# A change to a kernel

A Trainium2 kernel in raw Bass. Each change is traced through the code before it is run; then its result is given, and at the end why.

## The inputs

From the reference program:

~~~python
kernel_name = 'mk_adaln_ffn_d2_seqx_r4_d20c35'
~~~

The reference program's inputs, by name, type and shape:

~~~text
x: float32 [8, 256, 1024]
itok_B_3_7: int32 [8]
itok_B_6_15: int32 [8]
L0_cond_A: float32 [8, 1024, 16]
L0_cond_B: float32 [8, 16, 1024]
L0_ffn_W: float32 [1024, 1024]
L0_ffn_b: float32 [1024]
L0_ffn_A: float32 [1024, 32]
L0_ffn_Bmat: float32 [32, 1024]
L0_ffn_LiMEs: float32 [8, 32]
L1_cond_base_weight: float32 [1024, 1024]
L1_cond_base_bias: float32 [1024]
L1_cond_lora_A_w: float32 [32, 16, 1024]
L1_cond_lora_B_w: float32 [32, 1024, 16]
L1_ffn_weight: int8 [1024, 1024]
L1_ffn_weight_scale: float32 [1024, 1]
~~~

## The kernel

This version passes the check below. Parts that the changes do not touch are left out, as marked.

~~~python
import concourse.bass as bass
from concourse import mybir
from contextlib import ExitStack
F32 = mybir.dt.float32
F32R = mybir.dt.float32r
BF16 = mybir.dt.bfloat16
I8 = mybir.dt.int8
I32 = mybir.dt.int32
ALU = mybir.AluOpType
ACT = mybir.ActivationFunctionType
AX = mybir.AxisListType
P = 128
NB = 8
D = 1024
KC = D // P
HALF = D // 2
KH = KC // 2
RK = 16
NA0, NA1 = 8, 32
RZ = 32
NE = 8
NT = 2 * NB
NM = RZ + NE
# ... lines 24 to 30 stand in the diff
TINY = 2.0 ** -126
KB = 1024
def ffn_kernel(nc, x, ids, A0, B0, W0, early, kept, RT, b0, Bmat, Wb, bb, A1, B1, W8, out):
    ctx = ExitStack()
    with ctx:
        def sem(name):
            return ctx.enter_context(nc.semaphore(name))
# ... lines 38 to 40 left out
        at = lambda name, kb, shape, dt=F32: nc.alloc_sbuf_tensor_at(name, shape, dt, offset=base + int(kb * KB))
        wb_hi = at("wb_hi", 0, [P, KC, D], F32R)
        wb_lo = at("wb_lo", 32, [P, KC, D], F32R)
        w8_t = at("w8_t", 64, [P, KC, D], BF16)
        xr = [at(f"xr{s}", 80 + 8 * s, [P, 2, KC, P]) for s in range(3)]
        x1h = at("x1h", 104, [P, 3, KC, 2, P], F32R)
        a_t = at("a_t", 128, [P, 2, KC, 2 * P], BF16)
        ub = at("ub", 136, [P, 2, D], F32R)
        r1 = at("r1", 144, [P, D], F32R)
        r2 = at("r2", 148, [P, D], F32R)
        lora_r = at("lora_r", 152, [P, D], F32R)
        b1 = at("b1", 156, [P, 2, D], F32R)
# ... lines 53 to 59 left out
        bx_o = at("bx_o", 188, [P, NB, P])
# ... lines 61 to 65 left out
        wt_s = at("wt_s", 204.5, [NB * NE, P])
        wt_m = at("wt_m", 205, [NB * NE, 2, P])
        ident = at("ident", 206, [P, P])
        sel = at("sel", 206.5, [P, P])
        ident_bf = at("ident_bf", 207, [P, P], BF16)
        kept_s = at("kept_s", 207.25, [P, P + KC])
# ... lines 72 to 81 left out
        a0_raw = at("a0_raw", 28, [P, NA0, KC, RK])
        wb_raw = at("wb_raw", 32, [P, KC, D])
        a0_s = at("a0_s", 64, [P, KC, NB, RK])
# ... lines 85 to 100 left out
        ids_s = at("ids_s", 78.25, [1, 2 * NB], I32)
# ... lines 102 to 104 left out
        early_s = at("early_s", 100, [P, KC * NM + 2 * NE])
        m1 = early_s[:, 0:KC * NM].rearrange("p (k c) -> p k c", k=KC)
        lm_t, b0_bc = early_s[0:RZ, KC * NM:KC * NM + NE], early_s[:, KC * NM + NE:KC * NM + 2 * NE]
        pl = at("pl", 101.5, [P, NB, 2 * NE])
# ... lines 109 to 115 stand in the diff
        bias_g, ones_g = marks[:, 0:1], marks[:, 1:2]
        def pb(name, shape, dt=F32):
            return ctx.enter_context(nc.psum_tensor(name, shape, dt))
        pY = [pb(f"pY{i}", [P, HALF]) for i in range(2)]
        acc = [pb(f"acc{i}", [P, HALF]) for i in range(2)]
        pG = [pb(f"pG{i}", [P, HALF]) for i in range(2)]
        pT = pb("pT", [P, HALF])
        pH = pb("pH", [P, HALF])
        pT_bf = pT[:, :].bitcast(BF16)
        ids_in, b0_in, a0_in, early_in, kept_in = sem("ids_in"), sem("b0_in"), sem("a0_in"), sem("early_in"), sem("kept_in")
        rows_in, bb_loaded, rt_in = sem("rows_in"), sem("bb_loaded"), sem("rt_in")
        b1_in, w8_in = sem("b1_in"), sem("w8_in")
        a1_in = [sem(f"a1_in{b}") for b in range(NB)]
        xo_in = [sem(f"xo_in{b}") for b in range(NB)]
        xe_in = [sem(f"xe_in{b}") for b in range(2)]
# ... lines 131 to 138 stand in the diff
                                                          sem("lora_zero"))
        expand_made, r1_made, r2_made = sem("expand_made"), sem("r1_made"), sem("r2_made")
        b_picked, a1_picked, a0_picked, sel_made = sem("b_picked"), sem("a1_picked"), sem("a0_picked"), sem("sel_made")
        a1_turned = sem("a1_turned")
        bx_done, bx_read = sem("bx_done"), sem("bx_read")
        p_step, p_copied = sem("p_step"), sem("p_copied")
        lg_done, amax_ready, gmax_ready = sem("lg_done"), sem("amax_ready"), sem("gmax_ready")
# ... lines 146 to 160 stand in the diff
        quant_ready, abf_ready = sem("quant_ready"), sem("abf_ready")
        at_done, at_copied, bc_done, as_copied = sem("at_done"), sem("at_copied"), sem("bc_done"), sem("as_copied")
        w8_done, scaled_ready, out_ready = sem("w8_done"), sem("scaled_ready"), sem("out_ready")
        def wait_from(engine, semaphore, count):
            if count > 0:
                engine.wait_ge(semaphore, count)
# ... lines 167 to 173 left out
                engine.wait_ge(xm_in[b % 3], 32 * ((b - 2) // 3 + 1))
        def y_bank(t, half):
# ... lines 176 to 181 stand in the diff
        acc_use = lambda b, m: 4 * b + m
        block = ctx.enter_context(nc.Block())
        @block.sync
        def _(sp):
            def move(dst, src):
                return sp.dma_start(dst.bitcast(F32), src.bitcast(F32))
            sp.dma_start(ids_s[0:1, :], ids.rearrange("(o n) -> o n", o=1)).then_inc(ids_in, 16)
            sp.dma_start(b0_raw[:, :, :, :], B0).then_inc(b0_in, 16)
            for b in range(2):
                sp.dma_start(odd_piece(b), x[b, :, 1]).then_inc(xo_in[b], 16)
            sp.wait_ge(ids_in, 16)
            for b in range(KH):
                adapter = sp.value_load(ids_s[0:1, NB + b:NB + b + 1], min_val=0, max_val=NA1 - 1)
                sp.dma_start(a1_rows[b * RK:(b + 1) * RK, :], A1[bass.ds(adapter, 1)].rearrange("a r d -> (a r) d")
                             ).then_inc(a1_in[b], 16)
            sp.dma_start(a0_raw[:, :, :, :], A0).then_inc(a0_in, 16)
# ... lines 198 to 229 stand in the diff
            def load_x(b, part_of):
                rows = slice(part_of * KH, (part_of + 1) * KH)
                wait_from(sp, stored[b % 3][part_of], 16 * (b // 3))
                sp.dma_start(xr[b % 3][:, :, rows, :], x[b, :, :, rows]).then_inc(xm_in[b % 3], 16)
            def load_r1(b):
                sp.wait_ge(upd_done, 4 * b)
                rows = slice(b * RK, (b + 1) * RK)
# ... lines 237 to 276 left out
        def _(pool):
            nc.gpsimd.memset(ident[:, :], 0.0).then_inc(masks, 1)
            nc.gpsimd.iota(part[:, 0:1], pattern=[[0, 1]], base=0, channel_multiplier=1).then_inc(masks, 1)
            nc.gpsimd.iota(iota8[:, :], pattern=[[1, NE]], base=0, channel_multiplier=0).then_inc(masks, 1)
# ... lines 281 to 283 left out
            nc.gpsimd.affine_select(out=ident[:, :], in_=ident[:, :], compare_op=ALU.not_equal, fill=1.0,
                                    base=0, pattern=[[-1, P]], channel_multiplier=1).then_inc(masks, 1)
            nc.gpsimd.affine_select(out=expand[:, 0:NM], in_=expand[:, 0:NM], compare_op=ALU.not_equal, fill=1.0,
# ... lines 287 to 309 stand in the diff
                nc.gpsimd.tensor_tensor(x1h[:, t % 3, ks, 1, :], xr[(t // 2) % 3][:, t % 2, ks, :],
                                        x1h[:, t % 3, ks, 0, :].bitcast(F32), ALU.subtract).then_inc(x1_low, 1)
            def add_out(b, mp):
                pool.wait_ge(scaled_ready, 4 * b + mp + 1)
                rows = slice(2 * mp, 2 * mp + 2)
# ... lines 315 to 323 stand in the diff
                nc.gpsimd.tensor_copy(w8_t[:, k, :], w8_raw[:, k, :].bitcast(I8)).then_inc(w8_conv, 1)
# ... lines 325 to 336 left out
            for j in range(2):
                for mp in range(4):
                    pool.wait_ge(scaled_ready, 4 * LAST + 4 * j + mp + 1)
                    rows = slice(2 * mp, 2 * mp + 2)
                    nc.gpsimd.tensor_tensor(last[:, j, rows, :], scaled[:, mp % 2, 0:2 * P].rearrange("p (m n) -> p m n", m=2),
                                            last[:, j, rows, :], ALU.add).then_inc(out_ready, 1)
        @block.scalar
# ... lines 344 to 372 stand in the diff
                wait_from(act, h_done, b - 1)
                nc.scalar.copy(bx_e[:, b % 2, :], g_fac(b)[:, 3 * P:4 * P]).then_inc(bxe_read, 1)
            def mask_weights(b):
                wait_from(act, zc_done, b - 1)
                nc.scalar.activation(wt_m[:, b % 2, :], wt_s[:, :], ACT.Copy, scale=bmask[0:NB * NE, b:b + 1]
                                     ).then_inc(wtm_ready, 1)
            def factor_of_c(b):
                act.wait_ge(zc_done, b + 1)
                wait_from(act, c_made, b - 1)
                nc.scalar.activation(pt_s[:, b % 2, :], g_fac(b)[:, 2 * P:3 * P], ACT.Identity, bias=bias_g, scale=0.5
                                     ).then_inc(pt_copied, 1)
            def high_of_c(b):
# ... lines 385 to 422 stand in the diff
                ks = slice(half * KH, (half + 1) * KH)
                nc.scalar.copy(x1h[:, t % 3, ks, 0, :], xr[(t // 2) % 3][:, t % 2, ks, :]).then_inc(x1_high, 1)
# ... lines 425 to 428 left out
            def cast_h(b):
                act.wait_ge(h_done, b + 1)
                wait_from(act, y_done, 4 * (b - 1))
                nc.scalar.copy(ht[:, b % 2, :], pH[:, 0:2 * P]).then_inc(h_cast, 1)
# ... lines 433 to 441 left out
            def integer_of(t):
                wait_from(act, at_done, t)
                for half in range(2):
# ... lines 445 to 466 stand in the diff
                    copy_at(t - 1)
# ... lines 468 to 481 left out
        def _(dve):
# ... lines 483 to 488 stand in the diff
                instruction.then_inc(chain, 1)
# ... lines 490 to 496 left out
            nc.vector.tensor_copy(iota8_f[:, :], iota8[:, :])
# ... lines 498 to 528 stand in the diff
                                  ).to_broadcast([NM, NB, CG, RK])).then_inc(p_copied, 1)
            dve.wait_ge(p_step, 2)
            p_b = pT[:, 0:NB * NL].rearrange("r (b c) -> r b c", b=NB)
            nc.vector.tensor_copy(pl[:, :, :], p_b[:, :, RZ:NL])
            nc.vector.tensor_copy(pz[:, :, 0:RZ], p_b[:, :, 0:RZ])
            nc.vector.tensor_copy(pz[:, :, 2 * RZ:3 * RZ], p_b[:, :, 0:RZ]).then_inc(p_copied, 1)
            dve.wait_ge(lg_done, 1)
            lg = pH[:, 0:NB * 2 * NE].rearrange("p (b e) -> p b e", b=NB)
            link(nc.vector.tensor_tensor(hs[:, :, :], lg[:, :, 0:NE], b0_bc[:, :].unsqueeze(1).to_broadcast([P, NB, NE]),
                                         ALU.add))
            nc.vector.tensor_reduce(amax[:, 0:1], hs[:, :, :], AX.XY, ALU.max, apply_absolute_value=True
                                    ).then_inc(amax_ready, 1)
            nc.vector.tensor_reduce(amax[:, 1:2], lg[:, :, NE:2 * NE], AX.XY, ALU.max, apply_absolute_value=True
# ... lines 542 to 568 left out
            nc.vector.tensor_tensor(gate[:, :, :], gate[:, :, :], stat[:, :].unsqueeze(2).to_broadcast([P, NB, NE]),
# ... lines 570 to 576 stand in the diff
            def make_c(b):
                dve.wait_ge(pt_copied, b + 1)
                wait_from(dve, c_high, b - 1)
                wait_from(dve, c_ready, b - 1)
                wait_from(dve, h_done, b - 1)
                nc.vector.scalar_tensor_tensor(c_raw[:, b % 2, :, :], g_fac(b)[:, 0:2 * P].rearrange("p (j n) -> p j n", j=2),
                                               ones_g, pt_s[:, b % 2, :].unsqueeze(1).to_broadcast([P, 2, P]),
                                               ALU.add, ALU.mult).then_inc(c_made, 1)
            def low_of_c(b):
                dve.wait_ge(c_high, b + 1)
# ... lines 587 to 616 stand in the diff
                    x_arrived(dve, b)
                view = xr[b % 3][:, :, 2 * c:2 * c + 2, :].rearrange("p j k n -> p k j n")
# ... lines 619 to 641 left out
            def scale_out(b, mp):
# ... lines 643 to 645 left out
                if b == 0:
                    dve.wait_ge(kept_in, 16)
                for m2 in range(2):
                    m, cols = 2 * mp + m2, slice(m2 * 2 * P, (m2 + 1) * 2 * P)
# ... lines 650 to 668 stand in the diff
                if b >= 1:
# ... lines 670 to 697 left out
        def _(pe):
# ... lines 699 to 707 left out
            def project_odd(b):
                pe.wait_ge(xo_in[b], 16)
                pe.wait_ge(b_picked, b + 1)
                pe.wait_ge(a1_picked, 2)
                wait_from(pe, bx_read, b - 1)
                project(b, acc[b % 2], 0, odd_piece(b)).then_inc(bx_done, 1)
# ... lines 714 to 725 left out
            def u_part(i):
                half, pair = divmod(i, KH)
                pe.wait_ge(w0_in[i], 16)
                for k in range(2 * pair, 2 * pair + 2):
                    last = nc.tensor.matmul(pY[half][:, :], a0_s[:, k, :, :].rearrange("p b r -> p (b r)"), w0_t[:, half, k, :],
                                            start=(k == 0), stop=(k == KC - 1))
                if pair == KH - 1:
# ... lines 733 to 746 stand in the diff
            for k in range(KC):
# ... lines 748 to 794 stand in the diff
                    pe.wait_ge(c_ready, b + 1)
                    if b == 0:
# ... lines 797 to 803 stand in the diff
                    k = 2 * c + k2
                    cols = slice(k2 * 2 * P, (k2 + 1) * 2 * P)
                    nc.tensor.matmul(g_upd(b, c)[:, cols], r1[:, k * P:(k + 1) * P], c1[:, b % 2, :], start=True, stop=False)
                    last = nc.tensor.matmul(g_upd(b, c)[:, cols], r2[:, k * P:(k + 1) * P], c1[:, b % 2, :], start=False, stop=True)
                last.then_inc(upd_done, 1)
            def lora_a(b):
                pe.wait_ge(c_made, b + 1)
                wait_from(pe, as_copied, 2 * b - 1)
                wait_from(pe, ht_ready, b)
                if b == 0:
                    pe.wait_ge(q_ready, 2)
                    pe.wait_ge(sel_made, 1)
                nc.tensor.matmul(pH[:, 0:2 * P], q[:, b, :], c_raw[:, b % 2, :, :].rearrange("p j n -> p (j n)"), start=True, stop=False)
                nc.tensor.matmul(pH[:, 0:P], sel[:, :], bx_e[:, b % 2, :], start=False, stop=False)
                nc.tensor.matmul(pH[:, P:2 * P], sel[:, :], bx_o[:, b, :], start=False, stop=True).then_inc(h_done, 1)
            def product(t, half, ks):
# ... lines 820 to 828 stand in the diff
                    nc.tensor.matmul(y_bank(t, half)[:, :], lo, wb_hi[:, k, cols], start=False, stop=False)
# ... lines 830 to 835 stand in the diff
                    pe.wait_ge(quant_ready, half + 1)
                else:
                    pe.wait_ge(quant_ready, 2 * (t - 1) + half + 1)
            def lora_b(t, half):
                b, j = divmod(t, 2)
# ... lines 841 to 847 stand in the diff
                pe.wait_ge(scale_ready, t + 1)
                pe.wait_ge(ht_ready, (t + 1) // 2 + 1 if t + 1 < NT else NB)
                nc.tensor.transpose(pH[:, 2 * P:3 * P], a_scale[:, t:t + 1].to_broadcast([P, P]), ident[:, :]).then_inc(bc_done, 1)
                pe.wait_ge(abf_ready, 2 * t + 2)
                wait_from(pe, at_copied, t)
                if t == 0:
                    pe.wait_ge(q_ready, 2)
# ... lines 855 to 873 left out
            def turn_q():
                pe.wait_ge(ut_copied, 2)
                pe.wait_ge(wt_copied, 1)
                for k in range(KC):
                    last = nc.tensor.matmul(pH[:, P:2 * P], u_t[:, k, :], a1_all(k), start=(k == 0), stop=(k == KC - 1))
                last.then_inc(qu_done, 1)
            def pick_q():
                pe.wait_ge(qu_copied, 1)
                pe.wait_ge(q_ready, 1)
                for b in range(NB):
                    rows = slice(b * RK, (b + 1) * RK)
# ... lines 885 to 913 stand in the diff
                    by_w8(b - 1, 0)
                    by_w8(b - 1, 1)
                bank_free(t + 1, 0)
# ... lines 917 to 963 left out
def kernel(**inputs):
# ... lines 965 to 973 left out
    rows = _np.zeros((P, KC, 2 * RZ), _np.float32)
# ... lines 975 to 982 left out
    kept = _np.zeros((P, P + KC), _np.float32)
# ... lines 984 to 1005 left out
    for name, a in laid.items():
        a = _np.ascontiguousarray(a)
        arrays[f"in_{name}_dram"] = a
        args.append(nc.dram_tensor(f"in_{name}_dram", a.shape, _mybir.dt.from_np(a.dtype), kind="ExternalInput").ap())
    args.append(nc.dram_tensor("out_0_dram", (NB, P, 2, KC, P), F32, kind="ExternalOutput").ap())
# ... lines 1011 to 1014 left out
~~~

## The check

Each version is built for the chip and then run in the instruction-level simulator with its race detector on. The run must end, and the outputs must be finite and agree with the reference within bounds. A version can fail by a data race, a semaphore race, a deadlock, NaN or inf, wrong values, a read of memory that it has not written, or a refusal by the build. The simulator fills memory that was never written with NaN and refuses most reads of bytes that still belong to an earlier tile. The race detector takes semaphore waits and drains, with what follows from them, as order. Queue order serves between TensorE's matmuls and transposes, except in the row-tile case below; on another engine it does not order a compute instruction's write after an earlier compute instruction's read, whatever the distance. It also counts as data races, when nothing orders them, two engines on one PSUM bank and 32-partition quadrant, reads included; two matmuls from different row tiles of one tiling mode into one bank and quadrant; and two Pool instructions in which different Q7 cores both read or both write the same 16 partitions, the cores being counted from each operand's start partition. A wait on an engine's compute instruction covers its earlier compute instructions. Most reads of SBUF or PSUM bytes last written under another tensor's name are refused, padding included.

## Change 1, to the kernel above

~~~diff
--- before.py
+++ after.py
@@ -24,7 +24,7 @@
 NL = NM + NE
 CG = 4
 XST = 6
-WARM_UP = 70
+WARM_UP = 50
 FILL = 4
 MAGIC = 1.5 * 2.0 ** 23
 QMAX = 127.0
@@ -109,7 +109,8 @@
         rt = at("rt", 102, [P, KC, 2 * RZ])
         w8_raw = at("w8_raw", 96, [P, KC, D // 4], I32)
         w0_t = at("w0_t", 104, [P, 2, KC, HALF])
-        bb_in, bb_lo, bb_hi = at("bb_in", 136, [1, D]), at("bb_lo", 136, [1, D], F32R), at("bb_hi", 140, [1, D], F32R)
+        bb_in = at("bb_in", 136, [P, D])
+        selu = at("selu", 79, [P, 2, P], F32R)
         a1_rows = at("a1_rows", 176, [P, D])
         b1_raw = at("b1_raw", 180, [P, D])
         r_raw = at("r_raw", 184, [P, D])
@@ -131,8 +132,7 @@
         w0_in = [sem(f"w0_in{i}") for i in range(2 * KH)]
         wb_in = [sem(f"wb_in{i}") for i in range(2 * KH)]
         xm_in = [sem(f"xm_in{s}") for s in range(3)]
-        consts_in, r1_in, lora_in = sem("consts_in"), sem("r1_in"), sem("lora_in")
-        r1_first = [sem(f"r1_first{half}") for half in range(2)]
+        r1_in, lora_in = sem("r1_in"), sem("lora_in")
         stored = [[sem(f"stored{s}{part_of}") for part_of in range(2)] for s in range(3)]
         masks, marks_set, chain = sem("masks"), sem("marks_set"), sem("chain")
         rows_zero, pz_zero, pt_zero, q_zero, lora_zero = (sem("rows_zero"), sem("pz_zero"), sem("pt_zero"), sem("q_zero"),
@@ -146,15 +146,16 @@
         e1_in, e1_out, e2_in, e2_out = sem("e1_in"), sem("e1_out"), sem("e2_in"), sem("e2_out")
         gate_ready, wt_done, wt_copied, wtm_ready = sem("gate_ready"), sem("wt_done"), sem("wt_copied"), sem("wtm_ready")
         bb_high, bb_split, b1_high, b1_split = sem("bb_high"), sem("bb_split"), sem("b1_high"), sem("b1_split")
+        selu_made, u_chosen, r1_rows, r1_ends = sem("selu_made"), sem("u_chosen"), sem("r1_rows"), sem("r1_ends")
         u_done, u_copied, u_high, u_split = sem("u_done"), sem("u_copied"), sem("u_high"), sem("u_split")
         ut_done, ut_copied, rt_done, qu_done, qu_copied = (sem("ut_done"), sem("ut_copied"), sem("rt_done"), sem("qu_done"),
                                                            sem("qu_copied"))
         q_done, q_ready = sem("q_done"), sem("q_ready")
-        wb_high, wb_split, w8_conv = sem("wb_high"), sem("wb_split"), sem("w8_conv")
+        wb_high, wb_split_pool, wb_split_dve, w8_conv = sem("wb_high"), sem("wb_split_pool"), sem("wb_split_dve"), sem("w8_conv")
         bxe_done, bxe_read, zc_done, pt_copied = sem("bxe_done"), sem("bxe_read"), sem("zc_done"), sem("pt_copied")
         c_made, c_high, c_ready = sem("c_made"), sem("c_high"), sem("c_ready")
         upd_done, x1_made = sem("upd_done"), sem("x1_made")
-        x1_high, x1_low = sem("x1_high"), sem("x1_low")
+        x1_high, x1_low, x1_low_first = sem("x1_high"), sem("x1_low"), sem("x1_low_first")
         h_done, h_cast, ht_ready = sem("h_done"), sem("h_cast"), sem("ht_ready")
         y_done = sem("y_done")
         mag_ready, mag1_ready, scale_ready, inv_ready = sem("mag_ready"), sem("mag1_ready"), sem("scale_ready"), sem("inv_ready")
@@ -176,6 +177,10 @@
             return acc[half] if t == 1 else pY[half]
         def split_order(t, half):
             return 2 * t + half + 1
+        def wb_part(i):
+            rows, half, pair = i // KH, i // 2 % 2, i % 2
+            pair += 2 * rows
+            return half, slice(2 * pair, 2 * pair + 2), slice(half * HALF, (half + 1) * HALF)
         LAST = NB - 1
         g_fac = lambda b: pG[5 * b % 2]
         g_upd = lambda b, c: pG[(5 * b + 1 + c) % 2]
@@ -198,32 +203,28 @@
             sp.dma_start(early_s[:, :], early).then_inc(early_in, 16)
             for b in range(2, NB):
                 sp.dma_start(odd_piece(b), x[b, :, 1]).then_inc(xo_in[b], 16)
+                if b == 3:
+                    for row in (2 * RZ, 3 * RZ):
+                        sp.dma_start(bb_in[row:row + 1, :], bb.rearrange("(o n) -> o n", o=1)).then_inc(bb_loaded, 16)
+                if b == 4:
+                    sp.dma_start(rt[:, :, :], RT).then_inc(rt_in, 16)
             sp.dma_start(xr[0][:, 0, :, :], x[0, :, 0]).then_inc(xe_in[0], 16)
+            sp.wait_ge(rows_zero, 1)
+            sp.dma_start(r_raw[0:RZ, :], Bmat).then_inc(rows_in, 16)
+            sp.dma_start(r_raw[2 * RZ:3 * RZ, :], Bmat).then_inc(rows_in, 16)
+            sp.dma_start(r_raw[48:49, :], b0.rearrange("(o n) -> o n", o=1)).then_inc(rows_in, 16)
+            sp.dma_start(kept_s[:, :], kept).then_inc(kept_in, 16)
             for i in range(2 * KH):
                 half, pair = divmod(i, KH)
                 rows = slice(2 * pair, 2 * pair + 2)
                 sp.dma_start(w0_t[:, half, rows, :], W0[half, :, rows, :]).then_inc(w0_in[i], 16)
             for i in range(2 * KH):
-                half, pair = divmod(i, KH)
-                rows = slice(2 * pair, 2 * pair + 2)
-                sp.dma_start(wb_raw[:, rows, half * HALF:(half + 1) * HALF], Wb[half, :, rows, :]).then_inc(wb_in[i], 16)
-            def first_rows_of_u(half):
-                cols = slice(half * HALF, (half + 1) * HALF)
-                sp.wait_ge(u_high, half + 1)
-                move(r1[RZ:RZ + RK, cols], ub[0:RK, 0, cols]).then_inc(r1_first[half], 16)
-                move(r1[96:96 + RK, cols], ub[0:RK, 0, cols]).then_inc(r1_first[half], 16)
-                sp.wait_ge(u_split, half + 1)
-                move(r1[96 + RK:P, cols], ub[0:RK, 1, cols]).then_inc(r1_first[half], 16)
+                half, rows, cols = wb_part(i)
+                sp.dma_start(wb_raw[:, rows, cols], Wb[half, :, rows, :]).then_inc(wb_in[i], 16)
             sp.wait_ge(lora_zero, 1)
-            sp.wait_ge(bb_split, 1)
-            move(lora_r[2 * RZ:2 * RZ + 1, :], bb_hi[:, :]).then_inc(consts_in, 16)
-            move(lora_r[2 * RZ + 1:2 * RZ + 2, :], bb_lo[:, :]).then_inc(consts_in, 16)
-            sp.wait_ge(r2_made, 1)
-            first_rows_of_u(0)
             sp.wait_ge(b1_split, 1)
             for i, part_of_b1 in enumerate((0, 1, 0)):
                 move(lora_r[i * RK:(i + 1) * RK, :], b1[0:RK, part_of_b1, :]).then_inc(lora_in, 16)
-            first_rows_of_u(1)
             sp.dma_start(xr[1][:, 0, :, :], x[1, :, 0]).then_inc(xe_in[1], 16)
             sp.wait_ge(rt_done, 1)
             sp.dma_start(w8_raw[:, :, :], W8).then_inc(w8_in, 16)
@@ -287,23 +288,28 @@
                                     base=0, pattern=[[-1, NM]], channel_multiplier=1).then_inc(masks, 1)
             nc.gpsimd.affine_select(out=ident_bf[:, :], in_=ident_bf[:, :], compare_op=ALU.not_equal, fill=1.0,
                                     base=0, pattern=[[-1, P]], channel_multiplier=1).then_inc(masks, 1)
-            pool.wait_ge(ids_in, 16)
-            for b in range(KH, NB):
-                adapter = pool.value_load(ids_s[0:1, NB + b:NB + b + 1], min_val=0, max_val=NA1 - 1)
-                pool.dma_start(a1_rows[b * RK:(b + 1) * RK, :], A1[bass.ds(adapter, 1)].rearrange("a r d -> (a r) d")
-                               ).then_inc(a1_in[b], 16)
             nc.gpsimd.memset(lora_r[:, :].bitcast(F32), 0.0).then_inc(lora_zero, 1)
-            for b in range(NB):
-                adapter = pool.value_load(ids_s[0:1, NB + b:NB + b + 1], min_val=0, max_val=NA1 - 1)
-                pool.dma_start(b1_raw[b * RK:(b + 1) * RK, :], B1[bass.ds(adapter, 1)].rearrange("a r d -> (a r) d")
-                               ).then_inc(b1_in, 16)
-            pool.wait_ge(bb_loaded, 16)
+            nc.gpsimd.memset(q[:, :, :], 0.0).then_inc(q_zero, 1)
+            pool.wait_ge(bb_loaded, 32)
+            pool.wait_ge(q_zero, 1)
             pool.wait_ge(lora_zero, 1)
-            nc.gpsimd.tensor_copy(bb_hi[:, :], bb_in[:, :]).then_inc(bb_high, 1)
+            for i, row in enumerate((2 * RZ, 3 * RZ)):
+                nc.gpsimd.tensor_copy(lora_r[row:row + 1, :], bb_in[row:row + 1, :]).then_inc(bb_high, 1)
+                pool.wait_ge(bb_high, i + 1)
+            nc.gpsimd.tensor_tensor(lora_r[3 * RZ:3 * RZ + 1, :], bb_in[3 * RZ:3 * RZ + 1, :],
+                                    lora_r[3 * RZ:3 * RZ + 1, :].bitcast(F32), ALU.subtract).then_inc(bb_split, 1)
+            pool.wait_ge(bb_split, 1)
             pool.wait_ge(amax_ready, 2)
             nc.gpsimd.partition_all_reduce(gmax[:, :], amax[:, :], P, bass.bass_isa.ReduceOp.max).then_inc(gmax_ready, 1)
-            pool.wait_ge(bb_high, 1)
-            nc.gpsimd.tensor_tensor(bb_lo[:, :], bb_in[:, :], bb_hi[:, :].bitcast(F32), ALU.subtract).then_inc(bb_split, 1)
+            pool.wait_ge(r1_made, 1)
+            nc.gpsimd.tensor_tensor(r2[:, :], r_raw[:, :], r1[:, :].bitcast(F32), ALU.subtract).then_inc(r2_made, 1)
+            pool.wait_ge(b1_high, 1)
+            nc.gpsimd.tensor_tensor(b1[:, 1, :], b1_raw[:, :], b1[:, 0, :].bitcast(F32), ALU.subtract).then_inc(b1_split, 1)
+            for i in range(0, 2 * KH, 2):
+                half, rows, cols = wb_part(i)
+                pool.wait_ge(wb_high, i + 1)
+                nc.gpsimd.tensor_tensor(wb_lo[:, rows, cols], wb_raw[:, rows, cols], wb_hi[:, rows, cols].bitcast(F32),
+                                        ALU.subtract).then_inc(wb_split_pool, 1)
             def low_of_x1(t, half):
                 pool.wait_ge(x1_high, split_order(t, half))
                 ks = slice(half * KH, (half + 1) * KH)
@@ -315,9 +321,8 @@
                 view = xr[b % 3][:, :, rows, :].rearrange("p j m n -> p m j n")
                 nc.gpsimd.tensor_tensor(view, scaled[:, mp % 2, :].rearrange("p (m j n) -> p m j n", m=2, j=2), view,
                                         ALU.add).then_inc(out_ready, 1)
-            for t in range(2):
-                low_of_x1(t, 0)
-                low_of_x1(t, 1)
+            low_of_x1(1, 0)
+            low_of_x1(1, 1)
             pool.wait_ge(w8_in, 16)
             pool.wait_ge(q_done, 1)
             for k in range(KC):
@@ -344,29 +349,25 @@
         def _(act):
             act.wait_ge(masks, 6)
             nc.scalar.copy(first_act[:, :], ident[:, 0:1])
-            act.wait_ge(rows_zero, 1)
-            act.dma_start(r_raw[0:RZ, :], Bmat).then_inc(rows_in, 16)
-            act.dma_start(r_raw[2 * RZ:3 * RZ, :], Bmat).then_inc(rows_in, 16)
-            act.dma_start(r_raw[48:49, :], b0.rearrange("(o n) -> o n", o=1)).then_inc(rows_in, 16)
-            act.dma_start(bb_in[:, :], bb.rearrange("(o n) -> o n", o=1)).then_inc(bb_loaded, 16)
-            act.dma_start(kept_s[:, :], kept).then_inc(kept_in, 16)
-            act.dma_start(rt[:, :, :], RT).then_inc(rt_in, 16)
             act.wait_ge(ids_in, 16)
+            adapters = []
+            for b in range(KH, NB):
+                adapters.append(act.value_load(ids_s[0:1, NB + b:NB + b + 1], min_val=0, max_val=NA1 - 1))
+                act.dma_start(a1_rows[b * RK:(b + 1) * RK, :], A1[bass.ds(adapters[-1], 1)].rearrange("a r d -> (a r) d")
+                              ).then_inc(a1_in[b], 16)
             chosen = [act.value_load(ids_s[0:1, b:b + 1], min_val=0, max_val=NA0 - 1) for b in range(NB)]
             act.wait_ge(b0_in, 16)
             for b in range(NB):
                 nc.scalar.copy(bt[:, :, b, 0:RK], b0_raw[:, bass.ds(chosen[b], 1), :, :].rearrange("p a k r -> p (a k) r")
                                ).then_inc(b_picked, 1)
-            act.wait_ge(rows_in, 48)
-            nc.scalar.copy(r1[:, :], r_raw[:, :]).then_inc(r1_made, 1)
+            adapters = [act.value_load(ids_s[0:1, NB + b:NB + b + 1], min_val=0, max_val=NA1 - 1) for b in range(KH)] + adapters
+            for b in range(NB):
+                act.dma_start(b1_raw[b * RK:(b + 1) * RK, :], B1[bass.ds(adapters[b], 1)].rearrange("a r d -> (a r) d")
+                              ).then_inc(b1_in, 16)
             def read_bx(b):
                 act.wait_ge(bx_done, b + 1)
                 nc.scalar.copy(bx_o[:, b, :], acc[b % 2][:, 0:P]).then_inc(bx_read, 1)
-            for b in range(6):
-                read_bx(b)
-            act.wait_ge(b1_in, 16 * NB)
-            nc.scalar.copy(b1[:, 0, :], b1_raw[:, :]).then_inc(b1_high, 1)
-            for b in range(6, NB):
+            for b in range(NB):
                 read_bx(b)
             def read_even(b):
                 act.wait_ge(bxe_done, b + 1)
@@ -385,38 +386,37 @@
                 act.wait_ge(c_made, b + 1)
                 wait_from(act, upd_done, 4 * (b - 1))
                 nc.scalar.copy(c1[:, b % 2, :], c_raw[:, b % 2, :, :].rearrange("p j n -> p (j n)")).then_inc(c_high, 1)
-            def take_u(half):
+            def high_of_u(half):
                 cols = slice(half * HALF, (half + 1) * HALF)
                 act.wait_ge(u_done, half + 1)
                 if half == 0:
-                    act.wait_ge(consts_in, 32)
+                    act.wait_ge(bb_split, 1)
                 nc.scalar.copy(ub[:, 0, cols], pY[half][:, :]).then_inc(u_high, 1)
+            def raw_u(half):
+                cols = slice(half * HALF, (half + 1) * HALF)
                 nc.scalar.copy(u_raw[:, cols], pY[half][:, :]).then_inc(u_copied, 1)
+            def ends_of_r1(half):
+                cols = slice(half * HALF, (half + 1) * HALF)
+                act.wait_ge(u_chosen, half + 1)
+                act.wait_ge(r2_made, 1)
+                nc.scalar.copy(r1[3 * RZ:P, cols], acc[half][3 * RZ:P, :]).then_inc(r1_ends, 1)
             def copy_ut(half):
                 act.wait_ge(ut_done, half + 1)
                 nc.scalar.copy(u_t[:, half * KH:(half + 1) * KH, :], acc[half][:, :].rearrange("p (k n) -> p k n", k=KH)
                                ).then_inc(ut_copied, 1)
             read_even(0)
+            act.wait_ge(rows_in, 48)
+            nc.scalar.copy(r1[:, :], r_raw[:, :]).then_inc(r1_made, 1)
             act.wait_ge(e1_in, 1)
             nc.scalar.activation(prob[:, :, :], logit[:, :, :], ACT.Exp).then_inc(e1_out, 1)
+            act.wait_ge(b1_in, 16 * NB)
+            nc.scalar.copy(b1[:, 0, :], b1_raw[:, :]).then_inc(b1_high, 1)
             act.wait_ge(e2_in, 1)
             nc.scalar.activation(gate[:, :, :], gate[:, :, :], ACT.Exp, scale=-2.0).then_inc(e2_out, 1)
-            take_u(0)
-            copy_ut(0)
-            act.wait_ge(marks_set, 2)
-            act.wait_ge(wt_done, 1)
-            nc.scalar.copy(wt_s[:, :], pH[0:NB * NE, 0:P]).then_inc(wt_copied, 1)
-            act.wait_ge(wt_copied, 1)
-            mask_weights(0)
-            mask_weights(1)
-            factor_of_c(0)
-            high_of_c(0)
-            take_u(1)
             def high_of_wb(i):
-                half, pair = divmod(i, KH)
-                part_of = slice(2 * pair, 2 * pair + 2), slice(half * HALF, (half + 1) * HALF)
+                half, rows, cols = wb_part(i)
                 act.wait_ge(wb_in[i], 16)
-                nc.scalar.copy(wb_hi[:, part_of[0], part_of[1]], wb_raw[:, part_of[0], part_of[1]]).then_inc(wb_high, 1)
+                nc.scalar.copy(wb_hi[:, rows, cols], wb_raw[:, rows, cols]).then_inc(wb_high, 1)
             def high_of_x1(t, half):
                 act.wait_ge(x1_made, 4 * (t // 2) + 2 * half + 2)
                 wait_from(act, y_done, 2 * (t - 3) + 2)
@@ -445,22 +445,38 @@
                     act.wait_ge(quant_ready, 2 * t + half + 1)
                     cols = slice(half * HALF, (half + 1) * HALF)
                     nc.scalar.activation(a_bf[:, cols], quant[:, cols], ACT.Copy, bias=-MAGIC).then_inc(abf_ready, 1)
+            high_of_u(0)
+            act.wait_ge(marks_set, 2)
+            act.wait_ge(wt_done, 1)
+            nc.scalar.copy(wt_s[:, :], pH[0:NB * NE, 0:P]).then_inc(wt_copied, 1)
+            act.wait_ge(wt_copied, 1)
+            mask_weights(0)
+            ends_of_r1(0)
+            raw_u(0)
             act.wait_ge(a0_picked, 1)
             act.wait_ge(bx_done, NB)
             high_of_wb(0)
+            factor_of_c(0)
             high_of_wb(1)
+            high_of_c(0)
+            high_of_wb(2)
             high_of_x1(0, 0)
+            high_of_wb(3)
+            high_of_u(1)
+            copy_ut(0)
+            ends_of_r1(1)
+            raw_u(1)
+            high_of_wb(4)
+            high_of_x1(0, 1)
             copy_ut(1)
-            high_of_wb(2)
-            high_of_x1(0, 1)
+            for i in range(5, 2 * KH):
+                high_of_wb(i)
             act.wait_ge(qu_done, 1)
             nc.scalar.copy(qu_s[:, :], pH[:, P:2 * P]).then_inc(qu_copied, 1)
-            high_of_wb(3)
-            cast_h(0)
             high_of_x1(1, 0)
             high_of_x1(1, 1)
-            for i in range(4, 2 * KH):
-                high_of_wb(i)
+            cast_h(0)
+            mask_weights(1)
             for b in range(NB):
                 t = 2 * b
                 if b >= 1:
@@ -483,6 +499,7 @@
             nc.vector.memset(r_raw[:, :], 0.0).then_inc(rows_zero, 1)
             nc.vector.memset(pz[:, :, :], 0.0).then_inc(pz_zero, 1)
             nc.vector.memset(sel[:, :], 0.0).then_inc(pz_zero, 1)
+            nc.vector.memset(selu[:, :, :].bitcast(F32), 0.0).then_inc(pz_zero, 1)
             links = [0]
             def link(instruction):
                 links[0] += 1
@@ -498,31 +515,32 @@
             link(nc.vector.tensor_reduce(e32[:, :], ident[:, :].rearrange("p (g r) -> p r g", g=CG), AX.X, ALU.add))
             nc.vector.tensor_scalar(bmask[:, :], iota8_f[:, :], marks[:, 2:3], None, ALU.is_equal).then_inc(marks_set, 1)
             nc.vector.tensor_scalar(ones_g, marks[:, 3:4], 3.0, None, ALU.is_equal).then_inc(marks_set, 1)
-            dve.wait_ge(pz_zero, 2)
+            dve.wait_ge(pz_zero, 3)
             for col in (RZ, 96, 96 + RK):
                 nc.vector.tensor_copy(pz[:, :, col:col + RK], e32[:, 0:RK].unsqueeze(1).to_broadcast([P, NB, RK]))
             nc.vector.tensor_copy(sel[:, 0:3 * RK].rearrange("p (c r) -> p c r", c=3),
                                   e32[:, RK:2 * RK].unsqueeze(1).to_broadcast([P, 3, RK])).then_inc(sel_made, 1)
             nc.vector.memset(p_t[:, :, :, :], 0.0).then_inc(pt_zero, 1)
+            nc.vector.tensor_copy(selu[:, 0, RZ:RZ + RK], ident[:, 0:RK])
+            nc.vector.tensor_copy(selu[:, 0, 96:96 + RK], ident[:, 0:RK])
+            nc.vector.tensor_copy(selu[:, 1, 96 + RK:P], ident[:, 0:RK]).then_inc(selu_made, 1)
             dve.wait_ge(ids_in, 16)
             chosen = [dve.value_load(ids_s[0:1, b:b + 1], min_val=0, max_val=NA0 - 1) for b in range(NB)]
-            dve.wait_ge(a0_in, 16)
-            for b in range(NB):
-                last = nc.vector.tensor_copy(a0_s[:, :, b, :], a0_raw[:, bass.ds(chosen[b], 1), :, :].rearrange("p a k r -> p (a k) r"))
-            last.then_inc(a0_picked, 1)
             for part_of in range(2):
                 ks = slice(part_of * KH, (part_of + 1) * KH)
                 dve.wait_ge(a1_turned, part_of + 1)
                 nc.vector.tensor_copy(bt[:, ks, :, RK:2 * RK], pG[part_of][:, :].rearrange("p (k b r) -> p k b r", k=KH, b=NB)
                                       ).then_inc(a1_picked, 1)
+            dve.wait_ge(a0_in, 16)
+            for b in range(NB):
+                last = nc.vector.tensor_copy(a0_s[:, :, b, :], a0_raw[:, bass.ds(chosen[b], 1), :, :].rearrange("p a k r -> p (a k) r"))
+            last.then_inc(a0_picked, 1)
             dve.wait_ge(early_in, 16)
             nc.vector.tensor_copy(expand[0:RZ, NM:NL], lm_t).then_inc(expand_made, 1)
-            nc.vector.memset(q[:, :, :], 0.0).then_inc(q_zero, 1)
             dve.wait_ge(q_zero, 1)
-            nc.vector.tensor_copy(q[0:2 * RZ, :, 2 * RZ:2 * RZ + 2],
-                                  ident[0:2 * RZ, 48:49].unsqueeze(1).to_broadcast([2 * RZ, NB, 2]))
-            dve.wait_ge(r1_made, 1)
-            nc.vector.tensor_tensor(r2[:, :], r_raw[:, :], r1[:, :].bitcast(F32), ALU.subtract).then_inc(r2_made, 1)
+            for col in (2 * RZ, 3 * RZ):
+                nc.vector.tensor_copy(q[0:2 * RZ, :, col:col + 1],
+                                      ident[0:2 * RZ, 48:49].unsqueeze(1).to_broadcast([2 * RZ, NB, 1]))
             dve.wait_ge(pt_zero, 1)
             dve.wait_ge(p_step, 1)
             nc.vector.tensor_copy(p_t[:, :, :, 0:RK], pT[0:NM, 0:P].rearrange("m (b o r) -> m b o r", b=NB, o=1
@@ -570,7 +588,6 @@
                                     ALU.mult).then_inc(gate_ready, 1)
             def low_of_u(half):
                 dve.wait_ge(u_high, half + 1)
-                dve.wait_ge(u_copied, half + 1)
                 cols = slice(half * HALF, (half + 1) * HALF)
                 nc.vector.tensor_tensor(ub[:, 1, cols], pY[half][:, :], ub[:, 0, cols].bitcast(F32), ALU.subtract
                                         ).then_inc(u_split, 1)
@@ -587,30 +604,33 @@
                 low = slice(2 * RZ, 2 * RZ + 48)
                 nc.vector.tensor_tensor(c1[low, b % 2, :], c_raw[low, b % 2, :, :].rearrange("p j n -> p (j n)"),
                                         c1[low, b % 2, :].bitcast(F32), ALU.subtract).then_inc(c_ready, 1)
-            low_of_u(0)
-            dve.wait_ge(b1_high, 1)
-            nc.vector.tensor_tensor(b1[:, 1, :], b1_raw[:, :], b1[:, 0, :].bitcast(F32), ALU.subtract).then_inc(b1_split, 1)
-            make_c(0)
-            low_of_c(0)
-            low_of_u(1)
+            def middle_of_r1(half):
+                cols = slice(half * HALF, (half + 1) * HALF)
+                dve.wait_ge(u_chosen, half + 1)
+                dve.wait_ge(r2_made, 1)
+                nc.vector.tensor_copy(r1[RZ:RZ + RK, cols], acc[half][RZ:RZ + RK, :]).then_inc(r1_rows, 1)
             def take_q(part_of):
                 if part_of == 0:
                     dve.wait_ge(rt_done, 1)
-                    rows, cols = slice(0, 2 * RZ), slice(0, P)
+                    bank, rows, cols = pH, slice(0, 2 * RZ), slice(2 * P, 3 * P)
                 else:
                     dve.wait_ge(q_done, 1)
                     dve.wait_ge(q_ready, 1)
-                    rows, cols = slice(RZ, RZ + RK), slice(P, 2 * P)
+                    bank, rows, cols = pT, slice(RZ, RZ + RK), slice(P, 2 * P)
                 count = rows.stop - rows.start
                 nc.vector.tensor_copy(q[rows, :, 0:3 * RK].rearrange("p b (c r) -> p b c r", c=3),
-                                      pT[rows, cols].rearrange("p (b o r) -> p b o r", b=NB, o=1).to_broadcast([count, NB, 3, RK])
+                                      bank[rows, cols].rearrange("p (b o r) -> p b o r", b=NB, o=1).to_broadcast([count, NB, 3, RK])
                                       ).then_inc(q_ready, 1)
             def low_of_wb(i):
-                half, pair = divmod(i, KH)
-                rows, cols = slice(2 * pair, 2 * pair + 2), slice(half * HALF, (half + 1) * HALF)
+                half, rows, cols = wb_part(i)
                 dve.wait_ge(wb_high, i + 1)
                 nc.vector.tensor_tensor(wb_lo[:, rows, cols], wb_raw[:, rows, cols], wb_hi[:, rows, cols].bitcast(F32),
-                                        ALU.subtract).then_inc(wb_split, 1)
+                                        ALU.subtract).then_inc(wb_split_dve, 1)
+            def low_of_first_x1(half):
+                dve.wait_ge(x1_high, half + 1)
+                ks = slice(half * KH, (half + 1) * KH)
+                nc.vector.tensor_tensor(x1h[:, 0, ks, 1, :], xr[0][:, 0, ks, :], x1h[:, 0, ks, 0, :].bitcast(F32), ALU.subtract
+                                        ).then_inc(x1_low_first, 1)
             def make_x1(b, c):
                 dve.wait_ge(upd_done, 4 * b + c + 1)
                 if c == 0:
@@ -650,19 +670,25 @@
                     last = nc.vector.scalar_tensor_tensor(scaled[:, mp % 2, cols], acc[acc_use(b, mp) % 2][:, cols], ws_t[:, m:m + 1],
                                                           as_s[:, b % 2, :, :].rearrange("p j n -> p (j n)"), ALU.mult, ALU.mult)
                 last.then_inc(scaled_ready, 1)
+            low_of_u(0)
+            middle_of_r1(0)
+            make_c(0)
+            low_of_c(0)
+            low_of_wb(1)
             make_x1(0, 0)
             make_x1(0, 1)
-            low_of_wb(0)
-            take_q(0)
+            low_of_first_x1(0)
+            low_of_wb(3)
+            low_of_u(1)
+            middle_of_r1(1)
             make_x1(0, 2)
             make_x1(0, 3)
-            low_of_wb(1)
-            low_of_wb(2)
+            low_of_first_x1(1)
+            low_of_wb(5)
+            take_q(0)
             take_q(1)
-            low_of_wb(3)
+            low_of_wb(7)
             low_of_h(0)
-            for i in range(4, 2 * KH):
-                low_of_wb(i)
             for b in range(NB):
                 t = 2 * b
                 quantise(t)
@@ -733,14 +759,16 @@
                     last.then_inc(u_done, 1)
             def turn_u(half):
                 pe.wait_ge(u_copied, half + 1)
+                pe.wait_ge(r1_rows, half + 1)
+                pe.wait_ge(r1_ends, half + 1)
                 for i in range(KH):
                     k = half * KH + i
                     last = nc.tensor.transpose(acc[half][:, i * P:(i + 1) * P], u_raw[:, k * P:(k + 1) * P], ident[:, :])
                 last.then_inc(ut_done, 1)
             def a1_all(k):
                 return bt[:, k, :, RK:2 * RK]
-            def keep_busy():
-                for _ in range(FILL):
+            def keep_busy(count):
+                for _ in range(count):
                     nc.tensor.transpose(pY[0][:, 0:P], ident[:, :], ident[:, :])
             for b in range(NB):
                 pe.wait_ge(a1_in[b], 16)
@@ -748,47 +776,58 @@
                 last = nc.tensor.transpose(pG[k // KH][:, (k % KH) * P:(k % KH + 1) * P], a1_rows[:, k * P:(k + 1) * P], ident[:, :])
                 if k % KH == KH - 1:
                     last.then_inc(a1_turned, 1)
-            for b in range(KH + 1):
+            keep_busy(3 * FILL)
+            for b in range(KH):
                 project_odd(b)
-                keep_busy()
             pe.wait_ge(early_in, 16)
             pe.wait_ge(a0_picked, 1)
             for k in range(KC):
                 last = nc.tensor.matmul(pT[0:NM, 0:P], m1[:, k, :], a0_s[:, k, :, :].rearrange("p b r -> p (b r)"),
                                         start=(k == 0), stop=(k == KC - 1))
             last.then_inc(p_step, 1)
-            project_odd(KH + 1)
-            keep_busy()
+            project_odd(KH)
+            keep_busy(FILL)
             pe.wait_ge(p_copied, 1)
             pe.wait_ge(expand_made, 1)
             for b in range(NB):
                 last = nc.tensor.matmul(pT[:, b * NL:(b + 1) * NL], p_t[:, b, :, :].rearrange("m g r -> m (g r)"), expand[:, :],
                                         start=True, stop=True)
             last.then_inc(p_step, 1)
+            project_odd(KH + 1)
+            pe.wait_ge(rt_in, 16)
+            for k in range(KC):
+                last = nc.tensor.matmul(pH[0:2 * RZ, 2 * P:3 * P], rt[:, k, :], a1_all(k), start=(k == 0), stop=(k == KC - 1))
+            last.then_inc(rt_done, 1)
+            def logits(b):
+                pe.wait_ge(bx_read, b + 1)
+                return nc.tensor.matmul(pH[:, b * 2 * NE:(b + 1) * 2 * NE], bx_o[:, b, :], pl[:, b, :], start=True, stop=True)
+            pe.wait_ge(p_copied, 2)
+            for b in range(KH):
+                logits(b)
             project_odd(KH + 2)
+            logits(KH)
+            logits(KH + 1)
             project_odd(KH + 3)
-            pe.wait_ge(p_copied, 2)
-            pe.wait_ge(bx_read, NB)
-            for b in range(NB):
-                last = nc.tensor.matmul(pH[:, b * 2 * NE:(b + 1) * 2 * NE], bx_o[:, b, :], pl[:, b, :], start=True, stop=True)
-            last.then_inc(lg_done, 1)
+            logits(KH + 2)
+            logits(KH + 3).then_inc(lg_done, 1)
             project_even(0)
             for i in range(KH):
                 u_part(i)
             low_rank(0)
             u_part(KH)
-            u_part(KH + 1)
-            turn_u(0)
-            u_part(KH + 2)
             pe.wait_ge(gate_ready, 1)
             nc.tensor.transpose(pH[0:NB * NE, 0:P], gate[:, :, :].rearrange("p b e -> p (b e)"), ident[:, :]).then_inc(wt_done, 1)
-            u_part(KH + 3)
+            def choose_u(half):
+                pe.wait_ge(selu_made, 1)
+                pe.wait_ge(u_split, half + 1)
+                cols = slice(half * HALF, (half + 1) * HALF)
+                nc.tensor.matmul(acc[half][:, :], selu[:, 0, :], ub[:, 0, cols], start=True, stop=False)
+                nc.tensor.matmul(acc[half][:, :], selu[:, 1, :], ub[:, 1, cols], start=False, stop=True).then_inc(u_chosen, 1)
+            choose_u(0)
+            u_part(KH + 1)
             pe.wait_ge(kept_in, 16)
             mixing(0)
-            pe.wait_ge(rt_in, 16)
-            for k in range(KC):
-                last = nc.tensor.matmul(pT[0:2 * RZ, 0:P], rt[:, k, :], a1_all(k), start=(k == 0), stop=(k == KC - 1))
-            last.then_inc(rt_done, 1)
+            u_part(KH + 2)
             def update(b, c):
                 if c == 0:
                     wait_from(pe, r1_in, 48 * b)
@@ -797,7 +836,8 @@
                         pe.wait_ge(r2_made, 1)
                     wait_from(pe, x1_made, 4 * b)
                 if b == 0 and c % 2 == 0:
-                    pe.wait_ge(r1_first[c // 2], 48)
+                    pe.wait_ge(r1_rows, c // 2 + 1)
+                    pe.wait_ge(r1_ends, c // 2 + 1)
                 if c >= 2:
                     pe.wait_ge(x1_made, 4 * b + c - 1)
                 for k2 in range(2):
@@ -820,9 +860,14 @@
                 cols = slice(half * HALF, (half + 1) * HALF)
                 for k in ks:
                     if half == 0 and k % KH == 0:
-                        pe.wait_ge(x1_low, split_order(t, k // KH))
-                    if t == 0 and k % 2 == 0:
-                        pe.wait_ge(wb_split, half * KH + k // 2 + 1)
+                        if t == 0:
+                            pe.wait_ge(x1_low_first, k // KH + 1)
+                        else:
+                            pe.wait_ge(x1_low, split_order(t, k // KH) - 2)
+                    if t == 0 and k % 4 == 0:
+                        pe.wait_ge(wb_split_pool, half + 2 * (k // 4) + 1)
+                    if t == 0 and k % 4 == 2:
+                        pe.wait_ge(wb_split_dve, half + 2 * (k // 4) + 1)
                     hi, lo = x1h[:, t % 3, k, 0, :], x1h[:, t % 3, k, 1, :]
                     nc.tensor.matmul(y_bank(t, half)[:, :], hi, wb_hi[:, k, cols], start=(k == 0), stop=False)
                     nc.tensor.matmul(y_bank(t, half)[:, :], hi, wb_lo[:, k, cols], start=False, stop=False)
@@ -830,6 +875,7 @@
             def bank_free(t, half):
                 if t == 0:
                     pe.wait_ge(u_split, half + 1)
+                    pe.wait_ge(u_copied, half + 1)
                 elif t == 1:
                     pe.wait_ge(ut_copied, half + 1)
                 elif t == 2:
@@ -841,7 +887,7 @@
                 pe.wait_ge(ht_ready, b + 1)
                 pe.wait_ge(lora_in, 48 * (b + 1))
                 if t == 0:
-                    pe.wait_ge(consts_in, 32)
+                    pe.wait_ge(bb_split, 1)
                 nc.tensor.matmul(y_bank(t, half)[:, :], ht[:, b % 2, j * P:(j + 1) * P], lora_r[:, half * HALF:(half + 1) * HALF],
                                  start=False, stop=True).then_inc(y_done, 1)
             def transpose_a(t):
@@ -885,29 +931,40 @@
                     last = nc.tensor.matmul(pT[RZ:RZ + RK, P + b * RK:P + (b + 1) * RK], ident[:, rows], qu_s[:, rows],
                                             start=True, stop=True)
                 last.then_inc(q_done, 1)
+            def first_tile():
+                turn_u(0)
+                bank_free(0, 0)
+                product(0, 0, range(0, KH))
+                choose_u(1)
+                bank_free(0, 1)
+                product(0, 1, range(0, KH))
+                update(0, 2)
+                update(0, 3)
+                turn_u(1)
+                product(0, 0, range(KH, KC))
+                turn_q()
+                product(0, 1, range(KH, KH + 2))
+                pick_q()
+                product(0, 1, range(KH + 2, KC))
+                lora_a(0)
+                lora_b(0, 0)
+                lora_b(0, 1)
             update(0, 0)
             update(0, 1)
-            turn_u(1)
-            update(0, 2)
-            update(0, 3)
+            u_part(KH + 3)
             for b in range(NB):
                 t = 2 * b
-                bank_free(t, 0)
-                product(t, 0, range(0, 2))
-                if b >= 1:
+                if b == 0:
+                    first_tile()
+                else:
+                    bank_free(t, 0)
+                    product(t, 0, range(0, 2))
                     transpose_a(t - 1)
-                else:
-                    turn_q()
-                product(t, 0, range(2, 4))
-                if b == 0:
-                    pick_q()
-                product(t, 0, range(4, KC))
-                if b == 0:
-                    lora_a(0)
-                lora_b(t, 0)
-                bank_free(t, 1)
-                product(t, 1, range(KC))
-                lora_b(t, 1)
+                    product(t, 0, range(2, KC))
+                    lora_b(t, 0)
+                    bank_free(t, 1)
+                    product(t, 1, range(KC))
+                    lora_b(t, 1)
                 if b < LAST:
                     project_even(b + 1)
                 if b >= 1:
~~~

### Trace

1. Hunks in order.
 - `WARM_UP` becomes 50.
 - `bb_in` grows to `[P, D]` at 136; `selu` is new at 79 (1 KiB).
 - Semaphores: `consts_in`, `r1_first` and `wb_split` go; `selu_made`, `u_chosen`, `r1_rows`, `r1_ends`, `wb_split_pool`, `wb_split_dve` and `x1_low_first` come.
 - `wb_part` reorders the Wb pieces.
 - sync queue: takes the bb, RT, Bmat, b0 and kept loads; loses the r1 row moves of `first_rows_of_u`.
 - Pool: clears `q`, splits bb inside `lora_r`, makes `r2`, `b1` low and the even `wb_lo` pieces; loses adapter DMAs.
 - scalar: takes adapter DMAs; u is split into `high_of_u`, `raw_u`, `ends_of_r1`; new order.
 - vector: makes `selu`, `middle_of_r1`, odd `wb_lo`, first x1 low; `take_q(0)` reads pH instead of pT.
 - tensor: rt product moves early and into pH[0:64, 256:384]; logits are interleaved; `choose_u` and `first_tile` are new.

2. bb path. Rows 64 and 96 of `bb_in` are loaded, and Pool waits `bb_loaded` 32, the full total of two DMAs. Pool copies rows 64 and 96 into `lora_r`, waits `bb_high` 1 and 2, and then subtracts row 96 in place. `lora_zero` precedes. `q` now has ones in columns 64 and 96, taken from row 48, so h rows 64 and 96 are one and meet high and low of bb. `ub[:, 0]` lies over `bb_in` (136 to 140), and `high_of_u(0)` has `act.wait_ge(bb_split, 1)`. Closed.

3. `selu`: 79 to 80 KiB lies inside `w8_t` (64 to 80), piece k=7. Is it overwritten while still read? Pool's conversion has `pool.wait_ge(q_done, 1)`, and `pick_q` follows `choose_u(1)` on the tensor queue. Closed. Its clear is awaited by `dve.wait_ge(pz_zero, 3)`, and the reader waits `selu_made`. Smaller tiles near 79 are declared in left-out lines, and nothing is claimed of them. The location of `q`, now cleared earlier, is also left out.

4. `choose_u`: output rows 32..47 and 96..111 take ub high rows 0..15, and rows 112..127 take the low ones, as the old moves did. `acc[half]` was last read by `read_bx(6)` and `read_bx(7)`; `logits(7)` waits `bx_read` 8 beforehand. The vector engine reads acc rows 32..47 and the scalar engine rows 96..127. These are different quadrants of one bank, which the Trainium skill's PSUM page allows. `turn_u` overwrites acc after `r1_rows` and `r1_ends`. `r1` was read whole by Pool for `r2`, and both writers wait `r2_made`. Closed.

5. pY[half]: `low_of_u` dropped its wait on `u_copied`. Do scalar and vector read one bank together? `raw_u(half)` follows `ends_of_r1(half)`, which waits `u_chosen`, and `choose_u` waits `u_split`. So the vector read ends first. `bank_free(0, half)` waits both `u_split` and `u_copied`. Closed.

6. Wb pieces: i=0..7 give (half, pair) = (0,0), (0,1), (1,0), (1,1), (0,2), (0,3), (1,2), (1,3). Pool does 0, 2, 4, 6 and the vector engine 1, 3, 5, 7. The waits: k=0 gives pool 1 or 2, k=4 pool 3 or 4, k=2 dve 1 or 2, k=6 dve 3 or 4. They agree with the order. `x1_low` now starts at tile 1, and `split_order - 2` gives 1 for (1,0). Closed for the printed waits.

7. sync queue: `rt_done` now fires before the logits. Can the W8 load into 96..104 overwrite `pl` (101.5) or `early_s` (100) too soon? The queue first waits `b1_split`. Pool issues that after `amax_ready` 2, which the vector engine gives after `lg_done` and after the addition that reads `b0_bc`. The printed readers have finished. Closed.

8. Deadlock: `update(0, 0)` needs `r1_rows` 1, `r1_ends` 1 and `c_ready` 1. These need `u_chosen` 1 and zc, both issued earlier on tensor. `product(0, 0, range(0, KH))` needs x1 chunks 0 and 1, from updates 0 and 1. `choose_u(1)` needs `u_split` 2, from `u_part(7)`, issued earlier. `raw_u(1)` needs `copy_ut(0)`, whose `ut_done` 1 comes before `choose_u(1)`. The second half of x1 needs updates 2 and 3, issued before `product(0, 0, range(KH, KC))`. No cycle appears.

9. pH with the moved rt product. It is written into `pH[0:2 * RZ, 2 * P:3 * P]` and must last until `take_q(0)`. Logits and the gate transpose write columns 0..127 with start set; the PSUM page says that clears bits and not data. The values survive.

10. Who else uses pH around `take_q(0)`? The vector order is `low_of_first_x1(1)`, `low_of_wb(5)`, `take_q(0)`, `take_q(1)`. `take_q(0)` waits only `rt_done` and reads pH partitions 0..63, columns 256..383. On tensor, `turn_q` writes `pH[:, P:2 * P]` on all 128 partitions. Same bank, quadrants 0 and 1, disjoint columns. Does something order the two?

11. `turn_q` has `pe.wait_ge(ut_copied, 2)` and `pe.wait_ge(wt_copied, 1)`. The first comes from `copy_ut(1)` on scalar, after `ut_done` 2 and `x1_made` 4; the second is much older. Neither follows `take_q(0)`. The product before it waits `wb_split_dve` 3 (k=6, half 0), which is `low_of_wb(5)`, the instruction just before `take_q(0)` on vector. Its other waits are `x1_low_first` 2 and `wb_split_pool` 3, which also precede the read. The tensor wait on `q_ready` 1 stands in `pick_q`, after `turn_q`. So the matmuls of `turn_q` and the vector read of pH are unordered.

12. The other direction: `take_q(0)` waits on nothing after `turn_q`, so no order comes from there either. The six matmuls between k=6 and `turn_q` give elapsed time, not order. The old code had the rt result in pT, and `pick_q`, the next pT writer, waited `q_ready` 1; that guard did not move with the bank. The PSUM page says disjoint columns of one bank and quadrant still collide and that guarding must go by bank and quadrant. The scalar copy of `pH[:, P:2 * P]` into `qu_s` waits only `qu_done`, so it is a second unordered reader against `take_q(0)`.

13. Remaining: 16 register loads on scalar instead of 8; the Trainium skill does not say how many registers there are. Semaphores rise by about three.

14. Weighing: the unordered pair on pH, `take_q(0)` against `turn_q`, holds on every schedule, because printed waits bound both sides. The unseen locations of `q` and of the tiles near `selu` are only possible faults. The forecast is a data race through a PSUM bank conflict.

Verdict before the run: it fails with a data race (chance of passing: 6 in 100).

### Result

The version failed with a data race.

~~~text
PsumBankConflict: PSUM bank conflict (core 0): PE WRITE(pH) and the earlier DVE READ(pH) both use PSUM bank 7, partitions 0-31, and nothing orders them: the earlier instruction is DVE instruction #82 and engine PE is only synchronized with DVE instructions through #81.
Prior Instruction I-1460 : DVE TensorCopy wait:S[rt_done]>=1 out=[dt.float32@q_72_set:[[1024, 64], [128, 8], [1, 48]]] in=[dt.float32@pH_set+256:[[512, 64], [16, 8], [0, 3], [1, 16]]]  update:S[q_ready]++1
Current Instruction I-2369 :  PE Matmult wait:S[wt_copied]>=1 out=[dt.float32@pH_set+128:[[512, 128], [1, 128]]] in=[dt.float32@bt_62_set+16:[[2048, 128], [32, 8], [1, 16]], dt.float32@u_t_93_set:[[1024, 128], [1, 128]]] start_tensor_calc=True stop_tensor_calc=False tile_size=(128, 128) tile_position=(0, 0) 
~~~

## Trying a fix

Steps 11 and 12 found this fault. DVE instruction #82 is `take_q(0)`, reading `pH` from column 256; I-2369 is the first `turn_q` matmul, writing from column 128. PE knows only #81, `low_of_wb(5)`. A wait on `q_ready` 1 before that matmul is missing.

~~~diff
--- before.py
+++ after.py
@@ -919,4 +919,5 @@
                 last.then_inc(w8_done, 1)
             def turn_q():
+                pe.wait_ge(q_ready, 1)
                 pe.wait_ge(ut_copied, 2)
                 pe.wait_ge(wt_copied, 1)
~~~

The wait orders `take_q(0)` before every `turn_q` matmul and, through `qu_done`, before the scalar copy into `qu_s`. It makes no cycle: `take_q(0)` needs `rt_done` and the earlier vector work, whose last member `low_of_wb(5)` the preceding product already awaits as `wb_split_dve` 3. `take_q(1)`, the second increment, still comes after `pick_q`. The remaining risk is a hidden fault in left-out lines, such as the place of `q`; passing is likely. Chance of passing: 84 in 100.

The patched version passed the check.

The run confirms that the wait on `q_ready` 1 at the head of `turn_q` is enough for the check; the patched version was not run on a chip. It cures the fault, because the vector read now ends before the tensor write starts. It gives up the overlap of `take_q(0)` with `turn_q`, and the rt product stays in `pH`. The later wait on `q_ready` 1 in `pick_q` is now redundant. Calling `take_q(0)` earlier on the vector queue, with the new wait kept, is another possible place; no run tested it.

## Why change 1 failed

The rule, in the Trainium skill's PSUM page, goes by bank and 32-partition quadrant, so disjoint columns do not separate a tensor write from a vector read. Before the change the rt result lay in `pT`, whose next writer, `pick_q`, waited for its reader. That page says an overlap in time raises `PSUM_COLLISION` and mostly gives the reader wrong data, so a chip is exposed; the failing version was not run there.

The trace in hindsight. The forecast before the change was right. Step 11 decided it by following the waits of `turn_q` along the vector queue and finding that they stop one instruction short of `take_q(0)`. One clause of it is too strong: nothing orders the Pool subtraction behind `wb_split_pool` 3 before `take_q(0)`. That subtraction does not wait for `take_q(0)` either, so the wait gives no order and the conclusion stands.

Step 12's second pair, the scalar copy into `qu_s` against `take_q(0)`, was not reported separately. The patched version orders it too: the copy waits `qu_done`, which now follows the read.

The doubts of steps 3, 13 and 14 (tiles near `selu`, the location of `q`, 16 register loads) stayed open because the lines were left out or a limit was not known. The failing version was built, and the patched version keeps all of them unchanged and passes, so the check has no objection to them.

To carry over. When a PSUM result is moved to another bank, list the accesses to the new bank and quadrant, reads included, and check that waits, direct or through other engines, order every two that lie on different engines, even at disjoint columns; the guard in front of the old bank's next writer does not move with it.
